# A change to a kernel

A Trainium2 kernel in raw Bass. Each change is traced through the code before it is run; then its result is given, and at the end why.

## The inputs

From the reference program:

~~~python
kernel_name = 'mk_gnn_ffn_d4_gnn_r8_4c58d2'
~~~

The reference program's inputs, by name, type and shape:

~~~text
x: float32 [6250, 256]
src: int32 [100000]
dst: int32 [100000]
edge_attr_64: float32 [100000, 64]
node_vec1: float32 [6250, 1]
L0_gnn_ln_gamma: float32 [256]
L0_gnn_ln_beta: float32 [256]
L0_gnn_Wq: float32 [256, 256]
L0_gnn_bq: float32 [256]
L0_gnn_Wk: float32 [256, 256]
L0_gnn_bk: float32 [256]
L0_gnn_Wv: float32 [256, 256]
L0_gnn_bv: float32 [256]
L0_gnn_Wskip: float32 [256, 256]
L0_gnn_bskip: float32 [256]
L0_ffn_gamma: float32 [256]
L0_ffn_beta: float32 [256]
L0_ffn_Wr: float32 [256, 8]
L0_ffn_br: float32 [8]
L0_ffn_W1: float32 [8, 256, 512]
L0_ffn_b1: float32 [8, 512]
L0_ffn_W2: float32 [8, 512, 256]
L0_ffn_b2: float32 [8, 256]
L1_gnn_w0: float32 [256, 256]
L1_gnn_w1: float32 [256, 256]
L1_ffn_W_gat: float32 [256, 16]
L1_ffn_att_src: float32 [4, 4]
L1_ffn_att_dst: float32 [4, 4]
L1_ffn_b_gat: float32 [16]
L1_ffn_ln_gamma: float32 [16]
L1_ffn_ln_beta: float32 [16]
L1_ffn_W1: float32 [4, 256, 512]
L1_ffn_b1: float32 [4, 512]
L1_ffn_W2: float32 [4, 512, 256]
L1_ffn_b2: float32 [4, 256]
L1_ffn_edge_index: int32 [2, 131072]
L2_gnn_W_self: float32 [256, 256]
L2_gnn_W_func: float32 [256, 256]
L2_gnn_W_att: float32 [1, 576]
L2_ffn_router_w: float32 [8, 256]
L2_ffn_w1: float32 [8, 256, 256]
L2_ffn_b1: float32 [8, 256]
L2_ffn_w2: float32 [8, 256, 256]
L2_ffn_b2: float32 [8, 256]
L3_gnn_weight: float32 [256, 256]
L3_gnn_attn_l: float32 [4, 64]
L3_gnn_attn_r: float32 [4, 64]
L3_ffn_gate_w: float32 [256, 8]
L3_ffn_gate_b: float32 [8]
L3_ffn_w1: float32 [8, 256, 1024]
L3_ffn_b1: float32 [8, 1024]
L3_ffn_w2: float32 [8, 1024, 256]
L3_ffn_b2: float32 [8, 256]
~~~

## The kernel

This version passes the check below. Parts that the changes do not touch are left out, as marked.

~~~python
from contextlib import ExitStack
import concourse.bass as bass
from concourse import mybir
F32 = mybir.dt.float32
BF16 = mybir.dt.bfloat16
I32 = mybir.dt.int32
U32 = mybir.dt.uint32
ALU = mybir.AluOpType
ACT = mybir.ActivationFunctionType
AX = mybir.AxisListType
ds = bass.ds
P = 128
# ... lines 13 to 17 left out
Q = 4
# ... lines 19 to 21 left out
class Phase:
# ... lines 23 to 30 left out
    def sem(self, name):
        s = self.ctx.enter_context(self.nc.semaphore(f"{self.name}_{name}"))
        self.sems.append(s)
        return s
# ... lines 35 to 38 left out
    def __exit__(self, *exc):
        if exc[0] is None:
            if any(s is g for s in self.sems for g in self.gathered):
# ... lines 42 to 50 left out
def steps(eng, n, stages, lead=4, tail=0, unroll=2, in_order=False):
# ... lines 52 to 70 left out
def wait_free(eng, sem, count, q, need=1):
    if not fixed(q) or count >= need:
        eng.wait_ge(sem, count)
def bc(ap, axis, shape):
    return ap.unsqueeze(axis).to_broadcast(shape)
def make_constants(nc, core):
    with Phase(nc, "const") as ph:
        row_i = ph.sb("row_i", [P, P], I32)
        part_i = ph.sb("part_i", [P, 1], I32)
        made = ph.sem("made")
        with nc.Block() as block:
            @block.gpsimd
            def _(pool):
                pool.iota(row_i[:], pattern=[[1, P]], base=0, channel_multiplier=0).then_inc(made, 1)
                pool.iota(part_i[:], pattern=[[0, 1]], base=0, channel_multiplier=1).then_inc(made, 1)
                pool.memset(core.ident[:], 0.0).then_inc(made, 1)
                pool.memset(core.tri[:], 1.0).then_inc(made, 1)
                pool.memset(core.ones[:], 1.0).then_inc(made, 1)
                pool.wait_ge(made, 5)
                pool.affine_select(out=core.ident[:], in_=core.ident[:], compare_op=ALU.not_equal, fill=1.0,
                                   base=0, pattern=[[-1, P]], channel_multiplier=1).then_inc(made, 1)
                pool.affine_select(out=core.tri[:], in_=core.tri[:], compare_op=ALU.is_gt, fill=0.0,
                                   base=0, pattern=[[1, P]], channel_multiplier=-1).then_inc(made, 1)
            @block.vector
            def _(dve):
                dve.wait_ge(made, 7)
                dve.tensor_copy(core.row[:], row_i[:])
                dve.tensor_copy(core.part[:], part_i[:])
                dve.tensor_copy(core.ident_b[:], core.ident[:])
                for h in range(4):
                    dve.tensor_copy(core.ident4_b[:, h, :], core.ident[:])
# ... lines 102 to 105 left out
        self.tiles = -(-(self.cols + T) // (2 * Q)) * 2 * Q
# ... lines 107 to 110 left out
class Mover:
    def __init__(self, nc, ph, L, first, n, each=1, unroll=4):
        assert unroll * each <= 4 and first + n * each <= L.quads
        self.L, self.first, self.n, self.each, self.bufs = L, first, n, each, unroll * each
        self.rec = ph.sb("moved", [P, self.bufs, 5 * Q], I32)
        self.fetched = [ph.sem(f"fetched{k}") for k in range(self.bufs)]
        self.stored = [ph.gathered_sem(4 + k) for k in range(self.bufs)]
        self.taken = ph.sem("move_taken")
# ... lines 119 to 141 left out
    def move_buffer(self, pool, b, count):
        pool.wait_ge(self.fetched[b], count)
        pool.sem_inc(self.taken, 1)
# ... lines 145 to 149 left out
    def run(self, block, with_sp=True):
        if with_sp:
            @block.sync
            def _(sp):
                steps(sp, self.n, [(0, self.fetch(sp))], unroll=self.bufs // self.each)
                self.fetched_all(sp)
        @block.gpsimd
        def _(pool):
            self.start(pool)
            steps(pool, self.n, [(0, self.move(pool))], unroll=self.bufs // self.each)
# ... lines 160 to 164 left out
def load_edges(nc, core, ctx, L, extra=False):
    sb = lambda n, s, dt: ctx.enter_context(nc.sbuf_tensor(f"{L.name}_{n}", s, dt))
    L.src = sb("src", [P, L.tiles], I32)
    L.dst = sb("dst", [P, L.tiles], F32)
    L.extra = sb("extra", [P, L.tiles], F32) if extra else None
    L.block = sb("block", [1, L.tiles], I32)
    with Phase(nc, f"load_{L.name}") as ph:
        rec = ph.sb("rec", [P, L.tiles, 4], I32)
        loaded = ph.sem("loaded")
        with nc.Block() as block:
            @block.sync
            def _(sp):
                sp.dma_start(rec[:].rearrange("p t k -> p (t k)"),
                             L.dram.rearrange("(p t) k -> p (t k)", p=P)).then_inc(loaded, 16)
                sp.dma_start(L.block[:], L.block_d).then_inc(loaded, 16)
                sp.wait_ge(loaded, 32)
            @block.vector
            def _(dve):
                recf = rec[:].bitcast(F32)
                dve.wait_ge(loaded, 32)
                dve.tensor_copy(L.src[:], rec[:, :, 0])
                dve.tensor_copy(L.dst[:], recf[:, :, 1])
                if extra:
                    dve.tensor_copy(L.extra[:], recf[:, :, 2])
def count_edges(nc, core, L, src_d, dst_d, attr_d=None, watt_d=None, beside=None, clear=None):
# ... lines 190 to 195 left out
    with Phase(nc, f"count_{L.name}") as ph:
        mover = Mover(nc, ph, *beside) if beside else None
        cq = -(-C // Q)
        W = cq * Q
        src = ph.sb("src", [P, W], I32)
        dst = ph.sb("dst", [P, W], I32)
# ... lines 202 to 226 left out
        block_sb = ph.sb("block", [1, TE], I32)
# ... lines 228 to 231 left out
        listed, filled, d, placed, tot, colsum, colend, blksum, slots, nothing, written, attr_in, ewd = [
            ph.sem(n) for n in ("listed", "filled", "dve", "placed", "tot", "colsum", "colend", "blksum", "slots",
                                "nothing", "written", "attr_in", "attr_done")]
        AC = 23 if attr_d is not None else 0
        if attr_d is not None:
            attr = ph.sb("attr", [P, 2, AC, 64])
            w3 = ph.sb("w3", [P, 64])
            att_sem = [ph.sem("attr0"), ph.sem("attr1")]
# ... lines 240 to 244 left out
        with nc.Block() as block:
            @block.sync
            def _(sp):
# ... lines 248 to 269 left out
                if clear is not None:
                    sp.wait_ge(filled, 2)
                    sp.dma_start(clear.rearrange("(p r k) d -> p r (k d)", p=P, k=2),
                                 bc(zero[:], 1, [P, clear.shape[0] // (2 * P), 2 * D])).then_inc(placed, 16)
# ... lines 274 to 277 left out
                sp.wait_ge(placed, 16 + 16 * (clear is not None))
            @block.vector
            def _(dve):
# ... lines 281 to 285 left out
                dve.memset(dst[:], 1 << 20).then_inc(nothing, 1)
# ... lines 287 to 323 left out
                with dve.Fori(0, C // CC) as i:
                    c = lambda k: i * 5 + (n0 + k)
                    dve.tensor_tensor(oh[:, :, 1:], bc(buck[:, ds(i * CC, CC)], 1, [P, T, CC]),
                                      bc(core.row[:, 0:T], 2, [P, T, CC]), ALU.is_equal).then_inc(d, 1)
# ... lines 328 to 363 left out
                with dve.Fori(0, C // CC) as i:
                    c = lambda k: i * 4 + (n1 + k)
                    dve.tensor_tensor(oh[:, :, 1:], bc(buck[:, ds(i * CC, CC)], 1, [P, T, CC]),
                                      bc(core.row[:, 0:T], 2, [P, T, CC]), ALU.is_equal).then_inc(d, 1)
                    dve.wait_ge(d, c(1))
                    dve.tensor_tensor(oh[:, :, 1:], oh[:, :, 1:], bc(base[:], 2, [P, T, CC]), ALU.mult).then_inc(d, 1)
# ... lines 370 to 400 left out
            def _(pool):
                pool.iota(slot_i[:], pattern=[[1, TE]], base=0, channel_multiplier=0).then_inc(slots, 1)
                if mover:
                    mover.start(pool)
                    steps(pool, mover.n, [(0, mover.move(pool))], unroll=4)
class Own:
    def __init__(self, eng, sem, per, base=0):
        self.eng, self.sem, self.per, self.base = eng, sem, per, base
# ... lines 409 to 411 left out
    def mark(self, ins):
        self.k += 1
        ins.then_inc(self.sem, 1)
        assert self.k <= self.per
    def wait(self):
        self.eng.wait_ge(self.sem, self.first + self.k)
    def then(self, ins):
        self.mark(ins)
        self.eng.wait_ge(self.sem, self.first + self.k)
def copy_f(dve, out, in_):
    return dve.tensor_scalar(out, in_, 1.0, None, ALU.mult)
def rows_of(table, t, a=0, b=None):
    return table[ds(t * P, P), a:(table.shape[1] if b is None else b)]
def statistics(nc, core, inp, name, beside=None):
    with Phase(nc, name) as ph:
# ... lines 427 to 431 left out
        stat, own2, sq_ready = [ph.sem(n) for n in ("stat", "rest", "sq_ready")]
# ... lines 433 to 463 left out
            def _(act):
                act.wait_ge(own2, 8)
                act.activation(sq[:], ve[:], ACT.Sqrt).then_inc(sq_ready, 1)
def normalize(nc, core, out, name, add=True):
    with Phase(nc, name) as ph:
        z_ready = ph.sem("z_ready")
        with nc.Block() as block:
            @block.scalar
            def _(act):
                def scale(t, par):
                    act.activation(out[:, ds(t, 1), :].rearrange("p o d -> p (o d)"),
                                   core.x[:, ds(t, 1), :].rearrange("p o d -> p (o d)"), ACT.Identity,
                                   bias=core.nmean[:, ds(t, 1)], scale=core.rstd[:, ds(t, 1)]).then_inc(z_ready, 1)
                steps(act, T, [(0, scale)])
            if add:
                @block.vector
                def _(dve):
                    def add_z(t, par):
                        dve.wait_ge(z_ready, t + 1)
                        dve.tensor_tensor(core.x[:, ds(t, 1), :], core.x[:, ds(t, 1), :], out[:, ds(t, 1), :],
                                          ALU.add)
                    steps(dve, T, [(0, add_z)])
def load_transposed(nc, core, parts, name):
    with Phase(nc, name) as ph:
        raw = ph.sb("raw", [P, 2 * len(parts), D])
        tp = ph.ps("tp", [P, 2, 512])
        got, turned, copied = [ph.sem(n) for n in ("got", "turned", "copied")]
        pieces = []
        for k, (dst, w) in enumerate(parts):
            for r in range(-(-w.shape[0] // P)):
                pieces.append((2 * k + r, dst, w, r * P, min(P, w.shape[0] - r * P)))
        with nc.Block() as block:
            @block.sync
            def _(sp):
                for k, dst, w, r0, n in pieces:
                    sp.dma_start(raw[0:n, k, :], w[r0:r0 + n, :]).then_inc(got, 16)
            @block.tensor
            def _(pe):
                pe.wait_ge(got, 16 * len(pieces))
                i = 0
                for k, dst, w, r0, n in pieces:
                    for c in range(DC):
                        if i >= 2:
                            pe.wait_ge(copied, i - 1)
                        pe.transpose(tp[:, i % 2, 0:n], raw[0:n, k, c * P:(c + 1) * P],
                                     core.ident[0:n, 0:n]).then_inc(turned, 1)
                        i += 1
            @block.scalar
            def _(act):
                i = 0
                for k, dst, w, r0, n in pieces:
                    for c in range(DC):
                        act.wait_ge(turned, i + 1)
                        act.copy(dst[:, c, r0:r0 + n], tp[:, i % 2, 0:n]).then_inc(copied, 1)
                        i += 1
def project(nc, core, name, inp, nout, w_loads, w_sb=None, bias_loads=(), affine=None, add_to_x=False,
            stores=(), keep_z=None, to_sbuf=(), att=(), att_loads=(), beside=None):
    with Phase(nc, name) as ph:
        W = w_sb if w_sb is not None else ph.sb("w", [P, DC, nout])
# ... lines 523 to 533 left out
        (loaded, z_raw, aff, z_ready, turned, zt_ready, out_done, evac, own_att, sbuf_done, xadd) = [
            ph.sem(n) for n in ("loaded", "z_raw", "affine", "z_ready", "turned", "zt_ready", "out_done", "evac",
                                "own_att", "sbuf_done", "xadd")]
        st = [ph.sem("stored0"), ph.sem("stored1")]
# ... lines 538 to 541 left out
        with nc.Block() as block:
# ... lines 543 to 545 left out
            def _(sp):
                def ld(dst, src):
                    sp.dma_start(dst, src).then_inc(loaded, 16)
# ... lines 549 to 558 left out
                def store(t, par):
# ... lines 560 to 562 left out
                    for table, what, a, b, c0 in stores:
# ... lines 564 to 567 left out
                        sp.dma_start(rows_of(table, t, c0, c0 + b - a), src).then_inc(st[par], 16)
# ... lines 569 to 620 left out
            def _(dve):
# ... lines 622 to 639 left out
                def evacuate(t, par):
# ... lines 641 to 646 left out
                    dst = osb[:, par, :].rearrange("p (b w) -> p b w", b=banks)
# ... lines 648 to 650 left out
                    else:
                        dve.tensor_copy(dst, src).then_inc(evac, 1)
                    if att:
                        oa.at(t)
                        dve.wait_ge(evac, t + 1)
                        for k, (dst, c0, heads, width) in enumerate(att):
                            wait_free(dve, own_att, oa.first + (2 * k - 2), t, 1)
                            a = prod[:, k % 2, 0:heads * width]
                            oa.then(dve.tensor_tensor(a, osb[:, par, c0:c0 + heads * width],
                                                      attw[:, k, 0:heads * width], ALU.mult))
                            oa.mark(dve.tensor_reduce(dst[:, ds(t, 1), :].rearrange("p o d -> p (o d)"),
                                                      a.rearrange("p (h w) -> p h w", h=heads), AX.X, ALU.add))
                steps(dve, T, [(0, finish_z), (1, evacuate)])
G4 = 4
S8 = 8
def gather_quad(pool, table, ix, rows, sem, bound):
    for j in range(Q):
        pool.indirect_dma_start(rows[:, j, :], None, table, bass.IndirectOffsetOnAxis(ap=ix[:, j:j + 1], axis=0),
                                bounds_check=bound, oob_is_err=False).then_inc(sem, 16)
def blocks_of(nc, engine, L, q):
    _, vals = nc.values_load_multi_w_load_instructions(L.block[0:1, ds(q * Q, Q)], engines=(engine,),
                                                       min_val=0, max_val=T - 1,
                                                       skip_runtime_bounds_check_because="made below T on chip")
    return vals
def edge_max(nc, core, L, name, heads, table, width, val, best, queries=None, extra=None, kept=None,
             beside=None):
    H, W, dot = heads, width, queries is not None
    with Phase(nc, name) as ph:
        ix = ph.sb("ix", [P, G4, Q], I32)
        rows = ph.sb("rows", [P, G4, Q, W])
        parts = ph.sb("parts", [P, 2, P], BF16)
# ... lines 682 to 688 left out
        (made, ix_ready, taken, val_own, val_ready, parts_own, far_ready, pt_turned, pt_ready, mx_done, top_own,
         upd_own, s_ready, st_turned, st_ready, q_done, prod_own) = [ph.sem(n) for n in (
             "made", "ix_ready", "taken", "val_own", "val_ready", "parts_own", "far_ready", "pt_turned", "pt_ready",
             "mx_done", "top_own", "upd_own", "s_ready", "st_turned", "st_ready", "q_done", "prod_own")]
        zeroed = ph.sem("zeroed")
        got = [ph.gathered_sem(k) for k in range(G4)]
        s4 = ph.sb("s4", [P, S8, Q, P], BF16)
        minus_far = ph.sb("minus_far", [P, 1])
        if dot:
            st = ph.sb("st", [P, 2, Q, P])
            prod = ph.sb("prod", [P, Q, W])
            stp = ph.ps("stp", [P, Q, P], BF16)
            qe = ph.ps("qe", [P, Q, W])
        n = L.quads
        mover = Mover(nc, ph, beside, 0, n // 2, unroll=2) if beside else None
        with nc.Block() as block:
            if mover:
                @block.sync
                def _(sp):
                    steps(sp, n // 2, [(0, mover.fetch(sp))])
                    mover.fetched_all(sp)
            @block.gpsimd
            def _(pool):
                pool.memset(minus_far[:], -FAR).then_inc(made, 1)
                pool.memset(sel[:], 0.0).then_inc(made, 1)
                for k in range(3):
# ... lines 715 to 719 left out
                def gather(q, slot):
                    wait_free(pool, val_ready, q - (G4 - 1), q)
                    pool.wait_ge(ix_ready, q + 1)
                    pool.sem_inc(taken, 1)
                    gather_quad(pool, table, ix[:, slot % G4], rows[:, slot % G4], got[slot % G4], bound)
# ... lines 725 to 729 left out
                steps(pool, n, [(0, gather)] + [(0, move)] * bool(mover), unroll=4, lead=8)
            @block.scalar
            def _(act):
# ... lines 733 to 735 left out
                def copy_st(q, slot):
                    act.wait_ge(st_turned, q + 1)
# ... lines 738 to 743 left out
                def exclude(q, slot):
                    act.wait_ge(s_ready, q + 1)
# ... lines 746 to 751 left out
            def _(pe):
                pe.wait_ge(made, 5)
                def turn_s(q, slot):
                    pe.wait_ge(s_ready, q + 1)
# ... lines 756 to 758 left out
                    ins.then_inc(st_turned, 1)
# ... lines 760 to 790 left out
                steps(pe, n, [(1, turn_s), (2, query)] * dot + [(5, turn_parts), (6, spread)], unroll=S8, lead=16,
                      in_order=True)
            @block.vector
            def _(dve):
                op = Own(dve, parts_own, 5)
                dve.memset(parts[:], 0.0).then_inc(zeroed, 1)
                dve.wait_ge(zeroed, 1)
                def onehot(q, slot):
                    wait_free(dve, far_ready, q - 7, q)
                    if dot:
                        wait_free(dve, st_turned, q - 7, q)
                    dve.tensor_tensor(s4[:, slot], bc(core.row[:], 1, [P, Q, P]),
                                      bc(L.dst[:, ds(q * Q, Q)], 2, [P, Q, P]), ALU.is_equal).then_inc(s_ready, 1)
                def score(q, slot):
                    dve.wait_ge(got[slot % G4], (q - slot % G4) * (16 * Q // G4) + 16 * Q)
                    out = val[:, ds(q * Q, Q), :]
# ... lines 807 to 813 left out
                    else:
                        if kept is not None:
                            copy_f(dve, kept[:, ds(q * Q, Q), :], rows[:, slot % G4]).then_inc(val_ready, 1)
                        elif extra is not None:
# ... lines 818 to 822 left out
                def split(q, slot):
                    dve.wait_ge(val_ready, q + 1)
                    op.at(q)
                    v = val[:, ds(q * Q, Q), :]
# ... lines 827 to 843 left out
                def update(q, slot):
# ... lines 845 to 852 left out
                    for j in range(Q + (H > 1)):
# ... lines 854 to 859 left out
                        if k >= 0:
                            dve.wait_ge(top_own, q + 1 if H == 1 else q * Q + (k + 1))
                            wait_free(dve, upd_own, q * Q + k, q)
                            m = best[:, ds(b[k], 1), :]
                            dve.tensor_tensor(m, m, top[:, k, :].unsqueeze(1), ALU.max).then_inc(upd_own, 1)
                            yield
                steps(dve, n, [(0, onehot), (3, score), (4, split), (7, update)], lead=16,
                      unroll=S8)
def edge_sum(nc, core, L, name, acc, width, table=None, kept=None, heads=0, val=None, ma=None, slope=None,
             scale=1.0):
    H, W = heads, width
    HA = H * (2 if slope is not None else 1)
    R = W + H
    with Phase(nc, name) as ph:
        ix = ph.sb("ix", [P, G4, Q], I32)
        rows = ph.sb("rows", [P, G4, Q, W]) if kept is None else None
        s4 = ph.sb("s4", [P, G4 if H else S8, Q, P])
        o = ph.ps("o", [P, Q, 512])
        (ix_ready, taken, s_ready, out_done, acc_own, rows_used) = [ph.sem(n) for n in (
            "ix_ready", "taken", "s_ready", "out_done", "acc_own", "rows_used")]
        got = [ph.gathered_sem(k) for k in range(G4)]
        if H:
            s4b = ph.sb("s4b", [P, S8, Q, P], BF16)
# ... lines 883 to 888 left out
            stp = ph.ps("stp", [P, 2, 2 * Q, P], BF16)
            mep = ph.ps("mep", [P, 2, 512])
            st_turned, st_ready, me_done, e_own, ex_ready = [ph.sem(n) for n in (
                "st_turned", "st_ready", "me_done", "e_own", "ex_ready")]
            wide_ready = ph.sem("wide_ready")
            e_per = 4 if slope is not None else 2
            prepared = ph.sem("prepared")
        n = L.quads
        with nc.Block() as block:
            if kept is None:
                @block.gpsimd
                def _(pool):
                    bound = pool.to_reg(N - 1)
                    def gather(q, slot):
# ... lines 903 to 905 left out
                            wait_free(pool, out_done, (q - (G4 - 1)) * Q, q)
                        pool.wait_ge(ix_ready, q + 1)
                        pool.sem_inc(taken, 1)
                        gather_quad(pool, table, ix[:, slot % G4], rows[:, slot % G4], got[slot % G4], bound)
                    steps(pool, n, [(0, gather)], unroll=S8, lead=8)
            @block.scalar
            def _(act):
                def index(q, slot):
                    wait_free(act, got[slot % G4], (q - slot % G4) * (16 * Q // G4), q)
                    act.copy(ix[:, slot % G4, :], L.src[:, ds(q * Q, Q)]).then_inc(ix_ready, 1)
                def copy_st(q, slot):
                    act.wait_ge(st_turned, q + 1)
                    wait_free(act, me_done, q - 1, q)
                    act.copy(st[:, slot % 2], stp[:, slot % 2, 0:Q]).then_inc(st_ready, 1)
                def expo(q, slot):
                    act.wait_ge(e_own, (q + 1) * e_per)
                    wait_free(act, out_done, (q - 1) * Q, q)
                    act.activation(wr[:, slot % 2, :, W:R], e[:, slot % 2], ACT.Exp,
                                   scale=scale).then_inc(ex_ready, 1)
                def widen(q, slot):
                    act.wait_ge(s_ready, q + 1)
                    wait_free(act, out_done, (q - 3) * Q, q)
                    act.copy(s4[:, slot % G4], s4b[:, slot]).then_inc(wide_ready, 1)
                stages = [(0, index)] * (kept is None)
                if H:
                    stages += [(1, copy_st), (2, widen), (4, expo)]
                if stages:
                    steps(act, n, stages, unroll=S8, lead=8)
            @block.tensor
            def _(pe):
                def turn_s(q, slot):
                    pe.wait_ge(s_ready, q + 1)
                    wait_free(pe, st_ready, q - 1, q)
                    for j in range(Q):
                        ins = pe.transpose(stp[:, slot % 2, j, :], s4b[:, slot, j, :], core.ident_b[:])
                    ins.then_inc(st_turned, 1)
                def maxima(q, slot):
# ... lines 943 to 950 left out
                def collect(q, slot):
                    if H:
                        pe.wait_ge(rows_used, q + 1)
                        pe.wait_ge(wide_ready, q + 1)
                    else:
                        pe.wait_ge(s_ready, q + 1)
                        pe.wait_ge(got[slot % G4], (q - slot % G4) * (16 * Q // G4) + 16 * Q)
                    for j in range(Q):
                        wait_free(pe, acc_own, q * Q + (j - Q + 1), q)
                        rhs = wr[:, slot % 2, j, :] if H else rows[:, slot % G4, j, :]
                        ins = pe.matmul(o[:, j, 0:R], s4[:, slot % G4 if H else slot, j, :], rhs, start=True, stop=True)
                        ins.then_inc(out_done, 1)
                if H:
                    pe.wait_ge(prepared, 5 + 2 * (slope is not None))
# ... lines 965 to 970 stand in the diff
                    oe = Own(dve, e_own, e_per)
                    pre = Own(dve, prepared, 7).at(0)
                    if slope is not None:
                        m = ma[:, :, 0:H]
                        pre.then(dve.tensor_tensor(m, m, ma[:, :, H:], ALU.add))
                        pre.then(dve.scalar_tensor_tensor(out=m, in0=m, scalar=slope, in1=m,
                                                          op0=ALU.mult, op1=ALU.max))
                    hi, mid, lo = (ma_parts[:, :, k, :] for k in range(3))
                    pre.then(dve.tensor_copy(hi, ma[:, :, 0:HA]))
                    pre.then(dve.tensor_tensor(ma_rest[:], ma[:, :, 0:HA], hi, ALU.subtract))
# ... lines 981 to 983 left out
                def onehot(q, slot):
                    if H:
                        wait_free(dve, st_turned, q - 7, q)
                        wait_free(dve, wide_ready, q - 7, q)
                    else:
                        wait_free(dve, out_done, (q - 7) * Q, q)
                    dve.tensor_tensor((s4b if H else s4)[:, slot], bc(core.row[:], 1, [P, Q, P]),
                                      bc(L.dst[:, ds(q * Q, Q)], 2, [P, Q, P]), ALU.is_equal).then_inc(s_ready, 1)
                def exponent(q, slot):
# ... lines 993 to 1013 left out
                def weigh(q, slot):
                    yield
                    dve.wait_ge(ex_ready, q + 1)
                    if kept is None:
                        dve.wait_ge(got[slot % G4], (q - slot % G4) * (16 * Q // G4) + 16 * Q)
                        src = rows[:, slot % G4]
                    else:
                        src = kept[:, ds(q * Q, Q), kept.shape[2] - W:]
# ... lines 1022 to 1024 left out
                    dve.tensor_tensor(by_head(r[:, :, 0:W]), by_head(src), bc(r[:, :, W:R], 3, [P, Q, H, c]),
                                      ALU.mult).then_inc(rows_used, 1)
                def add(q, slot):
                    b = blocks_of(nc, mybir.EngineType.DVE, L, q)
                    for j in range(Q):
                        dve.wait_ge(out_done, q * Q + (j + 1))
                        wait_free(dve, acc_own, q * Q + j, q)
                        a = acc[:, ds(b[j], 1), :]
# ... lines 1033 to 1039 stand in the diff
    W = D
    with Phase(nc, name) as ph:
        tb = ph.sb("tb", [P, 2, table.shape[1]]) if table is not None else None
        v = ph.sb("v", [P, 2, D])
        den = ph.sb("den", [P, T, 2 * heads]) if heads else None
        has = ph.sb("has", [P, T, 2]) if select else None
        got = [ph.sem("got0"), ph.sem("got1")]
        own, pre = ph.sem("own"), ph.sem("pre")
        per = 1 + 2 * (heads > 0) + 2 * select
        with nc.Block() as block:
            if table is not None:
                @block.sync
                def _(sp):
                    def load(t, par):
                        wait_free(sp, own, (t - 1) * per, t)
                        sp.dma_start(tb[:, par, :], rows_of(table, t)).then_inc(got[par], 16)
                    steps(sp, T, [(0, load)])
            @block.vector
            def _(dve):
                flat = lambda ap: ap.rearrange("p o d -> p (o d)")
                if heads:
# ... lines 1061 to 1095 left out
        self.row = sb("row", [P, P])
# ... lines 1097 to 1102 left out
def load_x(nc, core, x):
    with Phase(nc, "load_x") as ph:
        zeroed, got = ph.sem("zeroed"), ph.sem("got")
        with nc.Block() as block:
            @block.vector
            def _(dve):
                dve.memset(core.x[:, T - 1, :], 0.0).then_inc(zeroed, 1)
            @block.sync
            def _(sp):
                sp.dma_start(core.x[:, 0:T - 1, :], x[0:(T - 1) * P, :].rearrange("(t p) d -> p t d", p=P)).then_inc(got, 16)
                sp.wait_ge(zeroed, 1)
                sp.dma_start(core.x[0:LAST, T - 1, :], x[(T - 1) * P:N, :]).then_inc(got, 16)
                sp.wait_ge(got, 32)
def store_x(nc, core, out):
    with Phase(nc, "store_x") as ph:
        stored = ph.sem("stored")
        with nc.Block() as block:
            @block.sync
            def _(sp):
                sp.dma_start(out[0:(T - 1) * P, :].rearrange("(t p) d -> p t d", p=P), core.x[:, 0:T - 1, :]).then_inc(stored, 16)
                sp.dma_start(out[(T - 1) * P:N, :], core.x[0:LAST, T - 1, :]).then_inc(stored, 16)
                sp.wait_ge(stored, 32)
# ... lines 1125 to 1128 left out
            def _(dve):
                for ap, v in items:
                    dve.memset(ap, v)
def layer0_gnn(nc, core, main, back, gat, spare, w):
# ... lines 1133 to 1135 left out
    with ExitStack() as ctx:
# ... lines 1137 to 1139 left out
        acc = sb("l0_acc", [P, T, D + 4])
        queries = acc[:, :, 0:D]
        with nc.sbuf_tensor("l0_z", [P, T, D], F32) as z:
# ... lines 1143 to 1159 left out
    runs = (k * N + experts * (S2 - 1)) // S2
# ... lines 1161 to 1164 left out
        self.runs = runs_of(experts, k)
# ... lines 1166 to 1170 left out
def route(nc, core, R, logits, mode, capacity=None):
    E, K, runs = R.E, R.K, R.runs
    with Phase(nc, f"{R.name}_route") as ph:
# ... lines 1174 to 1197 left out
        own, exp_in, exp_out, ranked, counted, numbered = [ph.sem(n) for n in (
# ... lines 1199 to 1202 left out
            def _(pool):
                pool.iota(run_i[:], pattern=[[1, runs]], base=0, channel_multiplier=0).then_inc(numbered, 1)
            @block.scalar
            def _(act):
                if mode == "all":
                    act.wait_ge(exp_in, 1)
                    act.activation(flat(s[:]), flat(s[:]), ACT.Exp).then_inc(exp_out, 1)
                else:
                    act.wait_ge(exp_in, 1)
                    act.activation(diff[:], diff[:], ACT.Exp).then_inc(exp_out, 1)
            @block.tensor
            def _(pe):
                pe.wait_ge(ranked, 1)
                pe.matmul(pre[:], core.tri[:], flat(both[:]), start=True, stop=True)
                pe.matmul(totp[:], core.ones[:], flat(both[:]), start=True, stop=True).then_inc(counted, 1)
# ... lines 1218 to 1301 left out
def dispatch(nc, core, R, z, sorted_rows):
    K, total = R.K, R.runs * S2
    with Phase(nc, f"{R.name}_put") as ph:
        rows = ph.sb("rows", [P, G4, D])
        ix = ph.sb("ix", [P, G4, K], I32)
        staged, taken = [ph.sem(n) for n in ("staged", "taken")]
        put = [ph.gathered_sem(k) for k in range(G4)]
        with nc.Block() as block:
            @block.sync
            def _(sp):
                for g in range(G4):
                    sp.wait_ge(put[g], 16 * K * len(range(g, T, G4)))
            @block.scalar
            def _(act):
                def stage(t, slot):
                    wait_free(act, put[slot], (t - slot) * (16 * K // G4), t)
                    act.copy(ix[:, slot, :], R.put[:, ds(t, 1), :].rearrange("p o k -> p (o k)"))
                    act.copy(rows[:, slot, :], z[:, ds(t, 1), :].rearrange("p o d -> p (o d)")).then_inc(staged, 1)
                steps(act, T, [(0, stage)], unroll=G4)
            @block.gpsimd
            def _(pool):
                bound = pool.to_reg(total - 1)
                def scatter(t, slot):
                    pool.wait_ge(staged, t + 1)
                    pool.sem_inc(taken, 1)
                    for k in range(K):
                        pool.indirect_dma_start(sorted_rows,
                                                bass.IndirectOffsetOnAxis(ap=ix[:, slot, k:k + 1], axis=0),
                                                rows[:, slot, :], None, bounds_check=bound,
                                                oob_is_err=False).then_inc(put[slot], 16)
                steps(pool, T, [(0, scatter)], unroll=G4)
def experts(nc, core, R, sorted_rows, results, w1, b1, w2, b2, act_fn, beside=None):
    E, _, HID = w1.shape
    HC = HID // P
    runs = R.runs
    with Phase(nc, f"{R.name}_ffn") as ph:
# ... lines 1338 to 1349 left out
        stored_seen = ph.sem("stored_seen")
        b_in, b_turned, b_ready, turned, xt_ready, h_done, ht_ready, y_done, y_ready = [ph.sem(n) for n in (
            "b_in", "b_turned", "b_ready", "turned", "xt_ready", "h_done", "ht_ready", "y_done", "y_ready")]
        x_in, w1_in, w2_in = [[ph.sem(f"{n}{k}") for k in range(2)] for n in ("x_in", "w1_in", "w2_in")]
        y_out = [ph.gathered_sem(k) for k in range(2)]
        mover = Mover(nc, ph, beside[0], beside[1], runs, unroll=2) if beside else None
        with nc.Block() as block:
# ... lines 1357 to 1377 left out
            def _(pool):
                def store(q, par):
                    pool.wait_ge(y_ready, q + 1)
                    pool.sem_inc(stored_seen, 1)
                    pool.dma_start(results[ds(q * S2, S2), :].rearrange("(h p) d -> p h d", p=P),
                                   ys[:, par]).then_inc(y_out[par], 16)
                if mover:
                    mover.start(pool)
                steps(pool, runs, ([(0, mover.move(pool))] if mover else []) + [(0, store)])
                pool.wait_ge(y_out[0], 8 * runs)
                pool.wait_ge(y_out[1], 8 * runs)
# ... lines 1389 to 1438 left out
            def _(dve):
                def copy_x(q, par):
                    dve.wait_ge(turned, q + 1)
                    wait_free(dve, h_done, (q - 1) * HC, q)
                    dve.tensor_copy(xt[:, par], xtp[:, par]).then_inc(xt_ready, 1)
                def finish(q, par):
                    dve.wait_ge(y_done, q + 1)
                    wait_free(dve, y_out[par], (q - par) * 8, q)
                    dve.tensor_tensor(ys[:, par], yp[:, par], bc(b2b[:, par, :], 1, [P, 2, D]),
                                      ALU.add).then_inc(y_ready, 1)
                steps(dve, runs, [(0, copy_x), (2, finish)])
def combine(nc, core, R, results, products=None):
# ... lines 1451 to 1453 left out
    with Phase(nc, f"{R.name}_take") as ph:
# ... lines 1455 to 1459 left out
        staged, taken, own, consts, clean = [ph.sem(n) for n in ("staged", "taken", "own", "consts", "clean")]
        got = [ph.gathered_sem(k) for k in range(G4)]
        with nc.Block() as block:
            @block.scalar
            def _(act):
                def stage(t, slot):
                    wait_free(act, got[slot], (t - slot) * (16 * K // G4), t)
                    act.copy(ix[:, slot, :], R.take[:, ds(t, 1), :].rearrange("p o k -> p (o k)")).then_inc(staged, 1)
                steps(act, T, [(0, stage)], unroll=G4)
            @block.gpsimd
            def _(pool):
                bound = pool.to_reg(total - 1)
                def gather(t, slot):
                    wait_free(pool, own, (t - 3) * K, t)
                    pool.wait_ge(staged, t + 1)
                    pool.sem_inc(taken, 1)
                    for k in range(K):
                        pool.indirect_dma_start(rows[:, slot, k, :], None, results,
                                                bass.IndirectOffsetOnAxis(ap=ix[:, slot, k:k + 1], axis=0),
                                                bounds_check=bound, oob_is_err=False).then_inc(got[slot], 16)
                steps(pool, T, [(0, gather)], unroll=G4)
# ... lines 1481 to 1514 left out
def mixture(nc, core, name, logits, mode, k, z, w1, b1, w2, b2, act_fn, capacity=None, beside=None):
# ... lines 1516 to 1522 left out
        combine(nc, core, R, results, products=z if capacity is not None else None)
def layer0_ffn(nc, core, gat, spare, w):
    with ExitStack() as ctx:
# ... lines 1526 to 1533 left out
        mixture(nc, core, "m0", logits, "top", 2, z, w["W1"], w["b1"], w["W2"], w["b2"], ACT.Gelu,
                beside=spare[2])
def layer1_gnn(nc, core, back, gat, w):
    feats = nc.dram_tensor("l1_feats", [T * P, D], F32).ap()
    with nc.sbuf_tensor("l1_acc", [P, T, D], F32) as acc:
# ... lines 1539 to 1564 left out
def gat_self(nc, core, acc, ma, own_rows):
    H, C = 4, 4
    with Phase(nc, "gat_self") as ph:
        e = ph.sb("e", [P, T, 2 * H])
        ex = ph.sb("ex", [P, T, H])
        own, ready, done = ph.sem("own"), ph.sem("ready"), ph.sem("done")
# ... lines 1571 to 1585 left out
            def _(act):
                act.wait_ge(ready, 1)
                act.activation(flat(ex[:]), flat(ex[:]), ACT.Exp).then_inc(done, 1)
def gat_scores(nc, core, acc, scores, w):
    H, C = 4, 4
    F = H * C
    with Phase(nc, "gat_scores") as ph:
# ... lines 1593 to 1600 left out
        own, loaded, rooted = ph.sem("own"), ph.sem("loaded"), ph.sem("rooted")
        with nc.Block() as block:
            @block.sync
            def _(sp):
                for k, a in enumerate((w["b_gat"], w["ln_gamma"], w["ln_beta"])):
                    sp.dma_start(cst[:, k, :], a.rearrange("(o n) -> o n", o=1).to_broadcast([P, F])
                                 ).then_inc(loaded, 16)
# ... lines 1608 to 1639 left out
            def _(act):
                act.wait_ge(own, 13)
                act.activation(root[:], var[:], ACT.Sqrt).then_inc(rooted, 1)
def layer1_ffn(nc, core, gat, w):
    HE = 16
    table = nc.dram_tensor("gat_table", [T * P, 4 + HE], F32).ap()
    with ExitStack() as ctx:
        sb = lambda n, s, dt=F32: ctx.enter_context(nc.sbuf_tensor(n, s, dt))
        scores = sb("gat_score4", [P, T, 4])
        a_src = sb("gat_asrc", [P, T, 4])
        ma = sb("gat_ma", [P, T, 8])
        acc = sb("gat_acc", [P, T, HE + 4])
        own_rows = sb("gat_own", [P, T, 4 + HE])
        statistics(nc, core, core.x, "gat_stat")
        with nc.sbuf_tensor("gat_kept", [P, gat.tiles, 4 + HE], F32) as kept:
            project(nc, core, "gat_proj", core.x, HE, [(0, w["W_gat"])],
                    stores=[(table, "out", 0, HE, 4), (table, a_src, 0, 4, 0)],
                    to_sbuf=[(own_rows[:, :, 4:], 0)],
                    att=[(a_src, 0, 4, 4), (ma[:, :, 4:], 0, 4, 4)],
                    att_loads=[(0, w["att_src"].rearrange("(o h) e -> o (h e)", o=1)),
                               (1, w["att_dst"].rearrange("(o h) e -> o (h e)", o=1))],
                    beside=(gat, 4 * T, 1))
            with ExitStack() as c4:
                load_edges(nc, core, c4, gat)
                copy_all(nc, "gat_copy", [(ma[:, :, 0:4], a_src[:]), (own_rows[:, :, 0:4], a_src[:])])
                edge_max(nc, core, gat, "gat_max", 4, table, 4 + HE, kept[:, :, 0:4], ma[:, :, 0:4], kept=kept)
                gat_self(nc, core, acc, ma, own_rows)
                edge_sum(nc, core, gat, "gat_sum", acc, HE, kept=kept, heads=4, val=kept[:, :, 0:4], ma=ma, slope=0.2)
        gat_scores(nc, core, acc, scores, w)
        with nc.sbuf_tensor("gat_z", [P, T, D], F32) as z:
            normalize(nc, core, z, "gat_norm", add=False)
            mixture(nc, core, "m1", scores, "top", 2, z, w["W1"], w["b1"], w["W2"], w["b2"], ACT.Gelu)
def copy_all(nc, name, pairs):
    with Phase(nc, name) as ph:
        with nc.Block() as block:
            @block.vector
            def _(dve):
                for dst, src in pairs:
                    dve.tensor_copy(dst, src)
def layer2_gnn(nc, core, main, w):
    feats = nc.dram_tensor("l2_feats", [T * P, D], F32).ap()
    scores_d = nc.dram_tensor("l2_scores", [T * P, 4], F32).ap()
    own_part = nc.dram_tensor("l2_own", [T * P, 2 * D], F32).ap()
    with ExitStack() as ctx:
# ... lines 1684 to 1686 left out
        ma = sb("l2_ma", [P, T, 2])
        score = sb("l2_score", [P, main.tiles, 1])
        load_transposed(nc, core, [(wt[:, :, 0:D], w["W_self"]), (wt[:, :, D:], w["W_func"])], "l2_turn")
        statistics(nc, core, core.x, "l2_stat")
        fill(nc, "l2_fill", [(z_src[:], 0.0), (ma[:], -FAR)])
# ... lines 1692 to 1697 left out
        acc = sb("l2_acc", [P, T, D + 1])
# ... lines 1699 to 1701 left out
def layer3_gnn(nc, core, src_d, dst_d, w):
    H, C = 4, D // 4
    table = nc.dram_tensor("l3_table", [T * P, D + 4], F32).ap()
    left = nc.dram_tensor("l3_left", [T * P, 4], F32).ap()
    with ExitStack() as ctx:
# ... lines 1707 to 1715 left out
        with Phase(nc, "l3_mix") as ph:
# ... lines 1717 to 1725 left out
            zeroed, listed, staged, taken, kept, own, ready, done, mix = [ph.sem(n) for n in (
                "zeroed", "listed", "staged", "taken", "kept", "own", "ready", "done", "mix")]
            got = [ph.gathered_sem(k) for k in range(G4)]
            with nc.Block() as block:
                @block.sync
                def _(sp):
                    sp.wait_ge(zeroed, 1)
                    with nc.allow_non_contiguous_dma("one number to a descriptor, 12500 of them"):
                        for k, v in enumerate((dst_d, src_d)):
                            sp.dma_start(idx[:, 0:T - 1, k], v[0:(T - 1) * P].rearrange("(t p) -> p t", p=P)
                                         ).then_inc(listed, 16)
                            sp.dma_start(idx[0:LAST, T - 1, k:k + 1], v[(T - 1) * P:N].rearrange("(p o) -> p o", o=1)
                                         ).then_inc(listed, 16)
                @block.scalar
                def _(act):
                    act.wait_ge(listed, 64)
                    def stage(t, slot):
                        wait_free(act, got[slot], (t - slot) * 8, t)
                        act.copy(ix[:, slot, :], idx[:, ds(t, 1), :].rearrange("p o k -> p (o k)")
                                 ).then_inc(staged, 1)
                    steps(act, T, [(0, stage)], unroll=G4)
                    act.wait_ge(ready, 1)
                    act.activation(alpha[:].rearrange("p t h -> p (t h)"), alpha[:].rearrange("p t h -> p (t h)"),
                                   ACT.Exp).then_inc(done, 1)
                @block.gpsimd
                def _(pool):
                    bound = pool.to_reg(N - 1)
                    def gather(t, slot):
                        wait_free(pool, kept, t - 3, t)
                        pool.wait_ge(staged, t + 1)
                        pool.sem_inc(taken, 1)
# ... lines 1757 to 1764 left out
                def _(dve):
                    dve.memset(idx[:], 0).then_inc(zeroed, 1)
                    def keep(t, slot):
                        dve.wait_ge(got[slot], (t - slot) * 8 + 32)
                        copy_f(dve, xt[:, ds(t, 1), :], rows[:, slot, 0:D].unsqueeze(1))
                        dve.tensor_tensor(alpha[:, ds(t, 1), :], lrow[:, slot, :].unsqueeze(1),
                                          rows[:, slot, D:D + H].unsqueeze(1), ALU.add).then_inc(kept, 1)
                    steps(dve, T, [(0, keep)], unroll=G4)
                    dve.wait_ge(kept, T)
# ... lines 1774 to 1797 left out
def gnn_stack_kernel(nc, a, out):
# ... lines 1799 to 1801 left out
    with ExitStack() as ctx:
        core = Core(nc, ctx)
        make_constants(nc, core)
        load_x(nc, core, a["x"])
        core.runs = runs_of(w[1]["W1"].shape[0], 2)
        core.sorted_rows = nc.dram_tensor("sorted_rows", [max(runs_of(w[k]["W1"].shape[0], 2) for k in (1, 3)) * S2, D],
                                          F32).ap()
        main, back = EdgeList(nc, "main", E, 46), EdgeList(nc, "back", E, 46)
        gat = EdgeList(nc, "gat", ei.shape[1], 64)
# ... lines 1811 to 1815 left out
        count_edges(nc, core, gat, ei[0], ei[1], beside=(main, first, columns - first))
# ... lines 1817 to 1850 left out
~~~

## The check

Each version is built for the chip and then run in the instruction-level simulator with its race detector on. The run must end, and the outputs must be finite and agree with the reference within bounds. A version can fail by a data race, a semaphore race, a deadlock, NaN or inf, wrong values, a read of memory that it has not written, or a refusal by the build. The simulator fills memory that was never written with NaN and refuses most reads of bytes that still belong to an earlier tile.

## Change 1, to the kernel above

~~~diff
--- before.py
+++ after.py
@@ -965,6 +965,16 @@
                     steps(pe, n, [(2, maxima), (1, turn_s), (5, collect)], unroll=S8, lead=8, in_order=True)
                 else:
                     steps(pe, n, [(2, collect)], unroll=S8, lead=8)
+            if kept is not None:
+                @block.gpsimd
+                def _(pool):
+                    def onehot(q, slot):
+                        wait_free(pool, st_turned, q - 7, q)
+                        wait_free(pool, wide_ready, q - 7, q)
+                        pool.sem_inc(taken, 1)
+                        pool.tensor_tensor(s4b[:, slot], bc(core.row[:], 1, [P, Q, P]),
+                                           bc(L.dst[:, ds(q * Q, Q)], 2, [P, Q, P]), ALU.is_equal).then_inc(s_ready, 1)
+                    steps(pool, n, [(0, onehot)], unroll=S8, lead=8)
             @block.vector
             def _(dve):
                 if H:
@@ -1033,7 +1043,8 @@
                         dve.tensor_tensor(a, a, o[:, j, 0:R].unsqueeze(1), ALU.add).then_inc(acc_own, 1)
                         yield
                 if H:
-                    steps(dve, n, [(0, onehot), (2, exponent), (4, weigh), (6, add)], unroll=S8, lead=8)
+                    steps(dve, n, [(0, onehot)] * (kept is None) + [(2, exponent), (4, weigh), (6, add)], unroll=S8,
+                          lead=8)
                 else:
                     steps(dve, n, [(0, onehot), (3, add)], unroll=S8, lead=8)
 def finish_gnn(nc, core, name, acc, heads, table=None, select=False):
~~~

### Trace

1. Hunk one adds, when `kept is not None`, a `@block.gpsimd` function. Its `onehot` waits on `st_turned` and `wide_ready`, increments `taken`, writes `s4b[:, slot]` (8 slots of [Q, P] BF16) from `core.row` and `L.dst`, and increments `s_ready`. It runs as `steps(pool, n, [(0, onehot)], unroll=S8, lead=8)`. Hunk two drops `(0, onehot)` from the DVE stage list when `kept` is given and leaves exponent, weigh and add at 2, 4 and 6.

2. Which call is affected? The printed one is "gat_sum", with `kept=kept, heads=4, slope=0.2`, so H = 4, and `s4b`, `st_turned` and `wide_ready` all exist under `if H:`. A kept call with H = 0 would lack those names, but `rows` is then None and `collect` would index it, so the passing code cannot contain one. Other calls are left out. A table call keeps its old gather block and its DVE onehot, since `* (kept is None)` is then 1. The two gpsimd blocks are exclusive by their conditions.

3. Are the new operands legal on Pool? `s4b` comes from `ph.sb`, `core.row` from `sb("row", [P, P])`, and `L.dst` from an `nc.sbuf_tensor` in `load_edges`, so all are SBUF. The Trainium skill's GPSIMD reference bars PSUM and nothing here is PSUM. It also lists elementwise two-input tensor_tensor as an ordinary Pool operation. Output is BF16 and inputs are F32. All patterns start at partition 0 and have three dims [P, 4, 128] with zero steps for the broadcast, so each Q7 core handles its own 16 partitions. Values are row numbers up to 127 against F32 destinations, and 0 or 1 is exact in BF16. The skill does not say outright that `is_equal` is taken on this engine, so a small risk of refusal remains.

4. Who writes the inputs first? `core.row` is copied by DVE in `make_constants`. `L.dst` is copied by DVE in `load_edges`, whose Block ends before the gat_sum Block begins. Is a block end enough for a different engine? The same block's `L.src` is consumed by ACT and `core.ident_b` by PE without any semaphore crossing the phases, so the Block boundary has to order cross-engine data. The exit code itself is left out. Nothing inside edge_sum writes either input on the printed lines.

5. First trips on Pool. For q = 0..7 the lead uses fixed q. `wait_free(pool, st_turned, q - 7, q)` has counts -7..0, all below need 1, so no wait is issued. Slots 0..7 are filled, and `s_ready` becomes 1..8. At q = 8 the slot is 0 and both waits ask for 1. `st_turned` reaches 1 with the last of the four transposes of q = 0 (`ins.then_inc(st_turned, 1)`). PE matmuls complete in program order by the skill, so all four reads of slot 0 are over. `wide_ready` reaches 1 when ACT's `act.copy(s4[:, slot % G4], s4b[:, slot])` for q = 0 completes. Both readers of slot 0 are therefore released before the overwrite.

6. Middle trip, q = 21: slot 5, waits for 14 on both, meaning q = 13, also slot 5, has been turned and widened. Last trip, q = n - 1: waits for n - 8, that is, the earlier use n - 9 of the same slot. The counts exist because PE and ACT process every q. Are there any other readers of `s4b`? `maxima` (943 to 950) and `exponent` (993 to 1013) are partly left out; the printed collect reads `s4`, not `s4b`. The slot protection is the same pair of counts as in the DVE version, so whatever held there on the counts holds here.

7. Could the DVE have read `s4b` by queue position alone? The printed `weigh` reads `kept` and `wr`, and `add` reads `o`; neither touches it. Lines inside exponent cannot be judged.

8. Pool cores are not barriered between consecutive instructions, the skill warns. Onehot q and q + 1 write different slots and neither reads Pool output. The write to slot 0 at q = 8 follows PE's turn, which follows `pe.wait_ge(s_ready, q + 1)`, so the completion of q = 0 on all cores is in the chain. No write-after-write is left loose.

9. `s_ready` semantics: are the increments from one source? The DVE onehot is no longer in its stage list, so only Pool increments it. The increments come from one engine with a FIFO queue, one per instruction, so count q + 1 means onehot 0..q are done. Waiters are PE `turn_s` and ACT `widen`, both at q + 1. `taken` gets n increments from Pool and no printed wait reads it. It is declared through `ph.sem` for every call, so the name exists here.

10. What did the removed DVE waits also order? Old onehot at tick t waited `st_turned` and `wide_ready` for t - 7. Remaining DVE work at tick t is exponent(t-2), weigh(t-4), add(t-6). Take t = 20: add(14) waits `out_done` 57 and up. PE collect(14) first passed `pe.wait_ge(wide_ready, q + 1)` = 15 and is queued after turn_s(18), whereas the old waits asked for 13. So the removed waits were looser than what DVE still observes through add. For `wr`, `act.wait_ge(e_own, ...)` and `wait_free(act, out_done, (q - 1) * Q, q)` precede `ex_ready`, and weigh waits `ex_ready` q + 1. At q = 16 that implies `out_done` at 60, so collect(14), the last reader of wr slot 0, has finished. That reuse is closed without onehot.

11. For `e` and `mep` reuse, the guarding lines in exponent and maxima are left out. The old onehot waits at tick t concerned only q = t - 8, while a two-slot reuse at exponent(t-2) needs q = t - 4 released. A wait that old could not have supplied it, so its removal opens no gap there.

12. Deadlock? Pool depends only on turn_s and widen of q - 8. Turn_s(q-8) needs s_ready q - 7, already produced by Pool, plus copy_st and PE's earlier collects, which need weigh of older q. Widen needs `out_done` (q-3)*Q, older again. Pool has no second duty in this block. The previous DVE order, with onehot in tick t ahead of exponent(t-2), is one valid execution of the new program. Splitting a queue only removes order edges, so no cycle appears.

13. Do `steps` work when the smallest DVE offset is 2? PE already runs `[(2, collect)]` and edge_max `[(5, turn_parts), (6, spread)]` through the same function, with no stage at 0. The lead of 8 covers the largest offset 6, so exponent starts at tick 2 with q = 0 and add at tick 6. The Pool list `[(0, onehot)]` with unroll 8, lead 8 has the form of the gather call. The first looped q is 8, where `q - 7` is at least 1, so an unconditional wait is right. Generator stages weigh and add still yield as before; their own semaphores are unchanged.

14. Weighing: no buffer grows. The riskiest new access is Pool's overwrite of `s4b[:, slot]` while PE and ACT may read the earlier quad; the lines `wait_free(pool, st_turned, q - 7, q)` and `wait_free(pool, wide_ready, q - 7, q)` close it. The residual risks are the Pool comparison being refused and the hidden lines of exponent. The forecast is that the version should pass.

Verdict before the run: it passes the check (chance of passing: 85 in 100).

### Result

The version was refused by the build.

~~~text
AssertionError: tensor_tensor on nc.gpsimd: is_equal with in0 dt.float32, in1 dt.float32 and out dt.bfloat16 has no Pool-engine datapath: with a floating-point out the Pool engine runs only pow, or add, subtract and mult on floating-point inputs (neuron-cc: NCC_IBIR766 "the Pool engine only supports pow/add/subtract/mult for float TensorTensor", or NCC_IXCG966 / NCC_IXCG083 when in0 is a 32- or 64-bit integer); use nc.vector.tensor_tensor
  line 977, in _: steps(pool, n, [(0, onehot)], unroll=S8, lead=8)
  line 62, in steps: emit(s, s % unroll, True)
  line 56, in emit: turns = [fn(s - lag, (slot - lag) % unroll) for lag, fn in stages if not peeled or 0 <= s - lag < n]
  line 975, in onehot: pool.tensor_tensor(s4b[:, slot], bc(core.row[:], 1, [P, Q, P]),
~~~

## Trying a fix

Steps 3 and 14 name this fault as a residual risk: `is_equal` on Pool. The message confirms it for line 975, with F32 `core.row` and `L.dst` and BF16 `s4b`. A repair must keep the comparison on Pool, as four `tensor_scalar` instructions with destination columns as pointer scalars.

~~~diff
--- before.py
+++ after.py
@@ -892,4 +892,5 @@
                 "st_turned", "st_ready", "me_done", "e_own", "ex_ready")]
             wide_ready = ph.sem("wide_ready")
+            hot_own = ph.sem("hot_own")
             e_per = 4 if slope is not None else 2
             prepared = ph.sem("prepared")
@@ -973,6 +974,9 @@
                         wait_free(pool, wide_ready, q - 7, q)
                         pool.sem_inc(taken, 1)
-                        pool.tensor_tensor(s4b[:, slot], bc(core.row[:], 1, [P, Q, P]),
-                                           bc(L.dst[:, ds(q * Q, Q)], 2, [P, Q, P]), ALU.is_equal).then_inc(s_ready, 1)
+                        for j in range(Q):
+                            if j == Q - 1:
+                                pool.wait_ge(hot_own, q * (Q - 1) + (Q - 1))
+                            pool.tensor_scalar(s4b[:, slot, j, :], core.row[:], L.dst[:, ds(q * Q + j, 1)], None,
+                                               ALU.is_equal).then_inc(s_ready if j == Q - 1 else hot_own, 1)
                     steps(pool, n, [(0, onehot)], unroll=S8, lead=8)
             @block.vector
~~~

The refused `tensor_tensor` is gone. Each quad issues three comparisons that raise `hot_own`; the fourth starts only at 3q + 3 and raises `s_ready`, so count q + 1 still covers the whole slot. The chief risk is that Pool's `tensor_scalar` refuses `is_equal` as well, or its register-held pointer scalar. Slot waits are unchanged, and no SBUF is added, so a pass is likelier than not. Chance of passing: 77 in 100.

The patched version passed the check.

The run confirms that Pool's `tensor_scalar` accepts `is_equal` with a float pointer scalar in the check; the patched version was not run on a chip. The patch cures the fault and keeps the change, at the price of four instructions per quad in place of one and a wait before the fourth. "A repair must keep the comparison on Pool, as four `tensor_scalar`" is too strong: the message leaves a Pool `tensor_tensor` add, subtract, mult and pow, and itself recommends `nc.vector.tensor_tensor`. That the added wait is needed was not tested.

## Why change 1 failed

The rule comes from the message: with a floating-point output, a Pool `tensor_tensor` runs only pow, or add, subtract and mult on floating-point inputs. `steps` emits the first `onehot` while the program is being built, so the assertion fires before any wait or slot count matters. Before the change the same comparison was issued on `dve`, the engine that the message recommends.

On a chip. The build refuses this version, so no program exists and nothing reaches a chip.

The trace in hindsight. Step 3 is where the forecast went wrong. It checked memory, start partition, dims and exactness of values, and argued from the skill that elementwise two-input tensor_tensor is an ordinary Pool operation. The GPSIMD reference works through add, and its engine table names add, mul and max. Legality was carried over from the opcode to `ALU.is_equal` with a bfloat16 output. The step admitted that `is_equal` was not confirmed, then left it as "a small risk", and step 14 kept it as a residual.

In the printed code before the change, every `ALU.is_equal` tensor_tensor sits on `dve`, while the printed Pool compute is `iota`, `memset` and `affine_select`. That is a warning, not proof. The run of the patched version shows that the limit belongs to the instruction form: the same comparison passes on Pool as `tensor_scalar`.

The counts in step 10 hold: `wide_ready` 15 comes from the own wait of `collect(14)`, and turn_s(18) stands before it in the PE order. The slot counts in steps 5 and 6 recount correctly.

To carry over. When a tensor_tensor moves from the Vector engine to Pool, check the ALU operation together with all three dtypes, not just that the opcode exists and the operands lie in SBUF: by this message, a tensor_tensor comparison with a floating-point output has no Pool datapath.
